# A change to a kernel

A Trainium2 kernel in raw Bass. Each change is traced through the code before it is run; then its result is given, and at the end why.

## The inputs

The reference program's inputs, by name, type and shape:

~~~text
x: float32 [32, 100, 256]
ctx_1024: float32 [32, 361, 256]
L0_xattn_Wq: float32 [256, 256]
L0_xattn_bq: float32 [256]
L0_xattn_Wkv: float32 [256, 512]
L0_xattn_bkv: float32 [512]
L0_ffn_centroids: float32 [8, 256]
L0_ffn_ln_g: float32 [8, 256]
L0_ffn_ln_b: float32 [8, 256]
L0_ffn_w1: float32 [8, 1024, 256]
L0_ffn_b1: float32 [8, 1024]
L0_ffn_w2: float32 [8, 256, 1024]
L0_ffn_b2: float32 [8, 256]
L1_xattn_Wq: float32 [256, 256]
L1_xattn_bq: float32 [256]
L1_xattn_Wk: float32 [256, 256]
L1_xattn_bk: float32 [256]
L1_xattn_Wv: float32 [256, 256]
L1_xattn_bv: float32 [256]
L1_xattn_Wo: float32 [256, 256]
L1_xattn_bo: float32 [256]
L1_xattn_g0: float32 [256]
L1_xattn_b0: float32 [256]
L1_xattn_g1: float32 [256]
L1_xattn_b1: float32 [256]
L1_ffn_Wg: float32 [8, 256]
L1_ffn_W1: float32 [8, 1024, 256]
L1_ffn_b1: float32 [8, 1024]
L1_ffn_Wo: float32 [256, 512]
L1_ffn_bo: float32 [256]
~~~

## The kernel

This version passes the check below. Parts that the changes do not touch are left out, as marked.

~~~python
from contextlib import ExitStack
import concourse.bass as bass
from concourse import mybir
ALU = mybir.AluOpType
ACT = mybir.ActivationFunctionType
F32 = mybir.dt.float32
BF16 = mybir.dt.bfloat16
F32R = mybir.dt.float32r
I32 = mybir.dt.int32
AX_X = mybir.AxisListType.X
NB, LQ, LK, D = 32, 100, 361, 256
DC = D // 128
LKP = LK + LK % 2
# ... lines 14 to 27 left out
KEPT = {"before": [LQ, LQ], "ones": [128, 128], "run": [128, E, NB], "pref": [LQ, E], "tile_no": [128, NTMAX],
        "tok_no": [LQ, 1], "ident": [128, 128]}
class Batch:
    def __init__(self, r, p, low):
        self.r, self.p, self.low = r, p, low
# ... lines 33 to 40 left out
def fixed(b):
    return Batch(b // 2, b % 2, b)
# ... lines 43 to 45 left out
def run_steps(engine, step):
    def peeled(t):
        step(fixed(t + 2).plus(-2), 0 <= t + 1 < NB, t + 2 < NB, 0 <= t < NB, 0 <= t - 1 < NB)
# ... lines 49 to 63 left out
        self.engine, self.sem, self.base, self.n = engine, sem, 0, 0
# ... lines 65 to 72 left out
def attention(nc, layer, t, env):
    H = 16 if layer == 0 else 8
    HD = D // H
    HT = ROWS // HD
    PER = DC * HT
    VW = 32 if layer == 0 else 64
    HG = 128 // VW
    NG = H // HG
    NP = H // 2
# ... lines 82 to 88 left out
    def place(pos):
        r, t = pos // PER, pos % PER
        return slice(ROWS * r, ROWS * r + ROWS), t // HT, t % HT
# ... lines 92 to 94 left out
    POS = {head_at(pos): pos for pos in range(H)}
    sems = []
    with ExitStack() as ctx:
        def sb(name, shape, dt=F32):
            return ctx.enter_context(nc.sbuf_tensor(tag + name, shape, dt))
        def sem(name):
            return stage_semaphore(nc, sems, tag + name)
        wq = sb("wq", [128, DC, D])
        bq = sb("bq", [128, DC])
        bk = sb("bk", [128, DC])
        bvb = sb("bvb", [LQ, D])
        ident = sb("ident", [128, 128])
# ... lines 107 to 112 left out
        ct = [sb(f"ct{p}", [128, DC, LKP]) for p in range(2)]
        ch = [sb(f"ch{p}", [128, DC, LKP], F32R) for p in range(2)]
        cl = [sb(f"cl{p}", [128, DC, LKP], F32R) for p in range(2)]
        wkh, wkl, wvh, wvl = (sb(n, [128, DC, D], F32R) for n in ("wkh", "wkl", "wvh", "wvl"))
# ... lines 117 to 126 left out
        V = [sb(f"V{p}", [128, 3, H, VW]) for p in range(2)]
        mx = sb("mx", [LQ, H], BF16)
        mxr = sb("mxr", [LQ, DC, 128], BF16)
        mxT = sb("mxT", [128, DC, LQ], BF16)
        MXM = sb("MXM", [128, DC, HT, LQ], BF16) if layer == 0 else mxT[:].unsqueeze(2)
        Pr = sb("Pr", [128, 3, H * LQ])
        wk, wv = (Pr[:, k, 0:DC * D].rearrange("p (c d) -> p c d", c=DC) for k in range(2))
        avs = sb("avs", [128, NG, LQ])
        oT = avs
        rs = sb("rs", [LQ, H])
        o = sb("o", [LQ, D])
        st = sb("st", [LQ, 6])
        NL = 2 if layer == 0 else 4
        APPLIED = (0, 1) if layer == 0 else (0, 3)
        mv = [sb(f"mv{k}", [LQ, 2]) for k in range(NL)]
        ve = [sb(f"ve{k}", [LQ, 1]) for k in range(NL)]
        rstd = [sb(f"rstd{k}", [LQ, 2 if layer == 0 and k == 1 else 1]) for k in range(NL)]
        nmr = [sb(f"nmr{k}", [LQ, 1]) for k in range(NL)]
        if layer == 0:
            xp = sb("xp", [LQ, D])
            var2 = sb("var2", [LQ, 1])
            rstd2 = sb("rstd2", [LQ, 1])
        keep = sb("keep", [LQ, D])
        rows = sb("rows", [128, DC, E])
        if layer == 1:
            wo = sb("wo", [128, DC, D])
            g0b, b0b, g1b, b1b, bob = (sb(n, [LQ, D]) for n in ("g0b", "b0b", "g1b", "b1b", "bob"))
            qtok = [sb(f"qtok{p}", [LQ, D]) for p in range(2)]
            o1 = sb("o1", [LQ, D])
            o2 = sb("o2", [LQ, D])
            o3 = sb("o3", [LQ, D])
            yg = [sb(f"yg{p}", [LQ, D]) for p in range(2)]
            gidx = [sb(f"gidx{p}", [LQ, 1], I32) for p in range(2)]
        ST = ctx.enter_context(nc.psum_tensor(tag + "ST", [128, GROUPS, 512], F32))
        SM = ctx.enter_context(nc.psum_tensor(tag + "SM", [128, 2, 512], F32))
# ... lines 162 to 167 stand in the diff
        cl_ready = sem("cl_ready")
        AFF = (RC + DC) * LQ
        loaded = sem("loaded")
        rest_loaded = sem("rest_loaded")
        xp_ready = sem("xp_ready")
        x_loaded = sem("x_loaded")
        x_rest_loaded = sem("x_rest_loaded")
        ct_loaded = [sem(f"ct_loaded{p}") for p in range(2)]
        pads_set = sem("pads_set")
        xh_ready = sem("xh_ready")
        xT_ps = sem("xT_ps")
        xT_sb = sem("xT_sb")
        q_ps = sem("q_ps")
        k_ps = sem("k_ps")
        v_ps = sem("v_ps")
        qf_ready = sem("qf_ready")
        q_hi_ready = sem("q_hi_ready")
        q_lo_ready = sem("q_lo_ready")
        ql_ready = sem("ql_ready")
        kt_ready = sem("kt_ready")
        kl_ready = sem("kl_ready")
        qm_ready = sem("qm_ready")
        k_evac = sem("k_evac")
# ... lines 191 to 205 left out
        var_ready = [sem(f"var_ready{k}") for k in range(NL)]
        rstd_ready = [sem(f"rstd_ready{k}") for k in range(NL)]
        nmr_ready = [sem(f"nmr_ready{k}") for k in range(NL)]
        var2_ready = sem("var2_ready")
        rstd2_ready = sem("rstd2_ready")
        attended_ready = sem("attended_ready")
        x_done = sem("x_done")
        qtok_biased = sem("qtok_biased")
        bias_ready = sem("bias_ready")
        keep_ready = sem("keep_ready")
        keep_stored = sem("keep_stored")
        x_stored = sem("x_stored")
        w1_loaded = sem("w1_loaded")
        dve_own = [sem(f"dve_own{k}") for k in range(3)]
        dve_turns = sem("dve_turns")
        pool_turns = env["pool_turns"]
        o1_ready = sem("o1_ready")
        o3_ready = sem("o3_ready")
        x3_ready = sem("x3_ready")
        oT_ps = sem("oT_ps")
        oT_sb = sem("oT_sb")
        wo_ps = sem("wo_ps")
        wo_used = sem("wo_used")
# ... lines 229 to 235 stand in the diff
        if layer == 0:
            rest += [(env["kept"][n], t[n]) for n in KEPT]
        if layer == 1:
            rest += [(wo, t["wo"])]
            rest += [(w, t[n].partition_broadcast(LQ))
                     for w, n in ((g0b, "g0"), (b0b, "b0"), (g1b, "g1"), (b1b, "b1"), (bob, "bo"))]
        FIRST_LOADED = 16 * len(first)
        REST_LOADED = 16 * len(rest)
        block = ctx.enter_context(nc.Block())
        @block.sync
        def _(sp):
# ... lines 247 to 252 stand in the diff
                sp.wait_ge(keep_ready, b.count(1, 1))
                sp.dma_start(t["keep"][bass.ds(b.at * LQ, LQ), :], keep[:]).then_inc(keep_stored, 16)
                if layer == 1:
# ... lines 256 to 265 stand in the diff
            for dst, src in rest:
                sp.dma_start(dst[:], src).then_inc(rest_loaded, 16)
            if layer == 0:
                sp.dma_start(X[0:LQ, 4:NB], t["x"][4:NB].rearrange("b q d -> q b d")).then_inc(x_rest_loaded, 16)
            for b in range(2, AHEAD):
                load(fixed(b))
            with sp.Fori(0, E) as i:
                for p in range(2):
                    load(Batch(i, p, p).plus(AHEAD))
                    store(Batch(i, p, p))
                sp.dma_start(env["w1"][:, bass.ds(i, 1)].rearrange("p o c f -> p (o c f)"),
                             t["w1"][:, bass.ds(i, 1)].rearrange("p o c f -> p (o c f)")).then_inc(w1_loaded, 16)
            with sp.Fori(E, (NB - 6) // 2) as i:
                for p in range(2):
                    load(Batch(i, p, p).plus(AHEAD))
                    store(Batch(i, p, p))
            for b in range(NB - 6, NB):
                if b + AHEAD < NB:
                    load(fixed(b + AHEAD))
                store(fixed(b))
            sp.wait_ge(keep_stored, 16 * NB)
            if layer == 1:
                sp.wait_ge(x_stored, 16 * NB)
            sp.wait_ge(w1_loaded, 16 * E)
        @block.tensor
        def _(pe):
# ... lines 292 to 296 left out
            def project_k(b, h):
# ... lines 298 to 301 left out
                summed(M1[:, 0:LKP], [(w(wkh), x(ch)), (w(wkh), x(cl)), (w(wkl), x(ch))]).then_inc(k_ps, 1)
            def project_v(b, kt, M, c0):
# ... lines 304 to 308 left out
                return summed(M[0:n, c0:c0 + D], [(x(ch), w(wvh)), (x(ch), w(wvl)), (x(cl), w(wvh))])
            def first_k(b):
                pe.wait_ge(cl_ready, b.count(1, 1))
                project_k(b, 0)
            def front(b):
# ... lines 314 to 318 left out
                for c in range(DC):
                    last = nc.tensor.transpose(M0[:, c * LQ:(c + 1) * LQ], xh[:, c * 128:(c + 1) * 128],
                                               ident[0:LQ, 0:LQ])
# ... lines 322 to 324 left out
            def project(b):
                pe.wait_ge(xT_sb, b.count(1, 1))
                for h in range(DC):
                    for c in range(DC):
                        last = nc.tensor.matmul(M0[:, h * LQ:(h + 1) * LQ], wq[:, c, h * 128:(h + 1) * 128],
# ... lines 330 to 335 left out
            def project_first(b):
                pe.wait_ge(qf_ready, b.count(1, 1))
                last = project_v(b, 0, M0, 0)
                if layer == 1:
                    for c in range(DC):
                        last = nc.tensor.transpose(M0[0:LQ, D + c * 128:D + (c + 1) * 128], qf[:, c, :], ident[:])
                last.then_inc(v_ps, 1)
            def score_rows(b, j):
# ... lines 344 to 347 left out
                for half in range(2):
                    rows, chunk, m = place(half * NP + j)
                    last = nc.tensor.matmul(SM[0:LQ, half, 0:LKP], QM[b.p][rows, chunk, m, :], KT[b.p][rows, chunk, :],
# ... lines 351 to 379 left out
            def values(b, kt):
                n = KTILES[kt][1]
                pe.wait_ge(exp_done, b.count(NS, kt + 1))
                for g in range(NG):
                    for j in range(HG):
                        h = g * HG + j
                        last = nc.tensor.matmul(M0[VW * j:VW * (j + 1), g * LQ:(g + 1) * LQ],
                                                V[b.p][0:n, kt, h, :], Pr[0:n, kt, POS[h] * LQ:(POS[h] + 1) * LQ],
                                                start=(kt == 0 and g == 0), stop=(kt == 2 and g == NG - 1))
                return last
            def out_transposes(b, out, routed):
                if out:
                    pe.wait_ge(o1_ready, b.count(1, 1))
                    for c in range(DC):
                        last = nc.tensor.transpose(M1[:, c * LQ:(c + 1) * LQ], o1[:, c * 128:(c + 1) * 128],
                                                   ident[0:LQ, 0:LQ])
                if routed:
                    src = keep if layer else xp
                    pe.wait_ge(xp_ready if layer == 0 else keep_ready, b.count(1, 1 - LAG))
                    for c in range(DC):
                        last = nc.tensor.transpose(M1[:, (RC + c) * LQ:(RC + c + 1) * LQ],
                                                   src[:, c * 128:(c + 1) * 128], ident[0:LQ, 0:LQ])
# ... lines 402 to 420 left out
            def start_k(nxt, nxt2, prev, tail):
# ... lines 422 to 424 left out
                first_k(nxt2)
            def step(b, fr, ahead, back, tail):
                nxt, nxt2, prev = b.plus(1), b.plus(2), b.plus(-1)
                def rows_of(*pairs):
# ... lines 429 to 439 left out
                rows_of(*((0,), ())[layer])
# ... lines 441 to 443 left out
                rows_of(*((1,), (0,))[layer])
                if back:
                    scores(b, 1)
                rows_of(*((2,), (1,))[layer])
                if back:
                    free_m0(nxt, fr)
                    values(b, 0)
                rows_of(*((3,), ())[layer])
                if back:
                    scores(b, 2)
                rows_of(*((4,), (2,))[layer])
                if tail:
                    if fr:
                        pe.wait_ge(v_evac, nxt.count(2, 1))
                    out_transposes(prev, layer == 1, prev.low >= LAG)
                if back:
                    values(b, 1)
                rows_of(*((5,), ())[layer])
                if tail:
                    out_product(prev, layer == 1, prev.low >= LAG)
                if back:
                    values(b, 2).then_inc(av_ps, 1)
                rows_of(*((6,), (3,))[layer])
                if ahead:
                    start_k(nxt, nxt2, prev, tail)
                rows_of(*((7,), ())[layer])
                if back:
                    pe.wait_ge(avs_copied, b.count(1, 1))
# ... lines 472 to 479 stand in the diff
            if layer == 1:
                for b in (NB, NB + 1):
                    pe.wait_ge(wo_used, b)
                    out_transposes(fixed(b), False, True)
                    out_product(fixed(b), False, True)
        @block.scalar
        def _(act):
            def copy_k(b, h):
                act.wait_ge(kl_ready, b.count(1))
                act.wait_ge(k_ps, b.count(2, h + 1))
                nc.scalar.activation(KF[:, h, :], M1[:, 0:LKP], ACT.Identity, bias=bk[:, h:h + 1]
                                     ).then_inc(k_evac, 1)
            def split_k(b):
                act.wait_ge(k_evac, b.count(2, 2))
                if b.low >= 2:
                    act.wait_ge(st_ps, b.count(NS, -NS))
                nc.scalar.activation(KT[b.p][:], KF[:], ACT.Copy).then_inc(kt_ready, 1)
                act.wait_ge(qf_ready, b.count(1, 1))
                if layer == 0:
                    nc.scalar.activation(q_hi[:], qf[:], ACT.Copy).then_inc(q_hi_ready, 1)
                else:
                    nc.scalar.activation(QM[b.p][:, :, 0, :], qf[:], ACT.Copy).then_inc(qm_ready, 1)
            def high_context(b):
                act.wait_ge(ct_loaded[b.p], b.r * 16 + 16)
                if b.low >= 2:
                    act.wait_ge(v_ps, b.count(2, -2))
                nc.scalar.activation(ch[b.p][:], ct[b.p][:], ACT.Copy).then_inc(ch_ready, 1)
            def copy_v(b, kt, M, c0):
                n = KTILES[kt][1]
                return nc.scalar.activation(V[b.p][0:n, kt, :, 0:HD],
                                            M[0:n, c0:c0 + D].rearrange("p (h d) -> p h d", h=H), ACT.Copy)
# ... lines 511 to 538 left out
            def projected(b):
# ... lines 540 to 542 left out
                for h in range(DC):
                    last = nc.scalar.activation(qf[:, h, :], M0[:, h * LQ:(h + 1) * LQ], ACT.Identity,
                                                bias=bq[:, h:h + 1])
# ... lines 546 to 572 left out
            def step(b, fr, ahead, back, tail):
                if fr:
                    front(b.plus(1))
                if ahead:
                    high_context(b.plus(2))
# ... lines 578 to 585 left out
                for s in range(NS):
                    if back:
                        n = KTILES[s][1]
                        act.wait_ge(st_ps, b.count(NS, s + 1))
                        nc.scalar.activation(Pr[0:n, s, :].rearrange("p (r q) -> p r q", r=GROUPS),
                                             ST[0:n, :, 0:PER * LQ], ACT.Exp, scale=SCALE).then_inc(exp_done, 1)
                    if fr and s == 0:
                        values_out(b.plus(1))
                    if tail and layer == 0 and s == 1:
                        attended_rows(b.plus(-1))
                    if tail and s == 2:
                        prev = b.plus(-1)
                        copy_out(prev, 0, RC + DC if prev.low >= LAG else DC)
                    if tail and layer == 0 and s == 2:
                        kept(b.plus(-1))
                    if ahead and s == 2:
                        input_rows(b.plus(2))
                if back:
                    act.wait_ge(av_ps, b.count(1, 1))
                    act.wait_ge(avt_ps, b.count(1))
                    nc.scalar.activation(avs[:], M0[:, 0:NG * LQ].rearrange("p (g q) -> p g q", g=NG), ACT.Copy
                                         ).then_inc(avs_copied, 1)
                if ahead:
# ... lines 609 to 619 stand in the diff
            run_steps(act, step)
            if layer == 1:
                copy_out(fixed(NB), DC, 2 * DC)
                kept(fixed(NB - 1))
                copy_out(fixed(NB + 1), DC, 2 * DC)
        @block.gpsimd
        def _(pool):
            def wait_apart():
                pool.sem_inc(pool_turns, 1)
            def power(k, b):
                pool.wait_ge(var_ready[k], b.count(1, 1))
                if k in APPLIED:
                    pool.wait_ge(xh_ready if k == 0 else keep_ready, b.count(1))
                n = rstd[k].shape[1]
                nc.gpsimd.tensor_tensor(rstd[k][:], ve[k][:].to_broadcast([LQ, n]), powers[:, 0:n], ALU.pow
                                        ).then_inc(rstd_ready[k], 1)
                if k in APPLIED:
                    pool.wait_ge(rstd_ready[k], b.count(1, 1))
                    wait_apart()
                    if layer == 0 and k == 1:
                        nc.gpsimd.tensor_scalar(var2[:], mv[k][:, 1:2], rstd[k][:, 1:2], LN_EPS, ALU.mult, ALU.add
                                                ).then_inc(var2_ready, 1)
                    nc.gpsimd.tensor_scalar(nmr[k][:], mv[k][:, 0:1], rstd[k][:, 0:1], -1.0, ALU.mult, ALU.mult
# ... lines 643 to 682 left out
            def low_parts(b):
# ... lines 684 to 686 left out
                nc.gpsimd.tensor_tensor(KL[b.p][:], KF[:], KT[b.p][:], ALU.subtract).then_inc(kl_ready, 1)
                if layer == 0:
# ... lines 689 to 691 left out
                    nc.gpsimd.tensor_tensor(qf[:], qf[:], q_hi[:], ALU.subtract).then_inc(q_lo_ready, 1)
            def low_context(b):
                pool.wait_ge(ch_ready, b.count(1, 1))
                if b.low >= 2:
                    pool.wait_ge(v_ps, b.count(2, -2))
                nc.gpsimd.tensor_tensor(cl[b.p][:], ct[b.p][:], ch[b.p][:], ALU.subtract).then_inc(cl_ready, 1)
            def masked_low(b):
                if b.low >= 1:
                    pool.wait_ge(st_ps, b.count(NS))
                if layer == 1:
                    pool.wait_ge(qm_ready, b.count(1, 1))
                    nc.gpsimd.tensor_tensor(QL[:, :, 0, :], qf[:], QM[b.p][:, :, 0, :], ALU.subtract
# ... lines 704 to 706 left out
                nc.gpsimd.tensor_tensor(
                    QL[:], qf[:].unsqueeze(2).to_broadcast([128, DC, HT, LQ]),
                    mask[:].unsqueeze(1).unsqueeze(3).to_broadcast([128, DC, HT, LQ]), ALU.mult).then_inc(ql_ready, 1)
            def masked_max(b):
# ... lines 711 to 713 left out
                nc.gpsimd.tensor_tensor(
                    MXM[:], mxT[:].unsqueeze(2).to_broadcast([128, DC, HT, LQ]),
                    mask_bf[:].unsqueeze(1).unsqueeze(3).to_broadcast([128, DC, HT, LQ]), ALU.mult).then_inc(mxm_ready, 1)
# ... lines 717 to 720 left out
            def step(b, fr, ahead, back, tail):
# ... lines 722 to 735 left out
                if ahead and layer == 1:
                    if tail:
                        pool.wait_ge(o1_ready, prev.count(1, 1))
                    low_context(nxt2)
# ... lines 740 to 742 left out
                    power(0, nxt2)
                if ahead and layer == 0:
                    low_context(nxt2)
                if tail and layer == 0:
                    attended_twice(prev)
                if ahead and layer == 1 and nxt2.low + 1 < NB:
                    gather_rows(nxt2.plus(1))
                if fr:
                    masked_low(nxt)
                if ends:
                    power(3, prev2)
                if fr and layer == 0:
                    value_bias(nxt)
                if fr and layer == 1:
                    query_bias(nxt)
                if ahead and layer == 1 and nxt2.low + 1 < NB:
                    gather(nxt2.plus(1))
                if back and layer == 1:
                    queries_added(b)
            if layer == 1:
                for b in range(2):
                    gather_rows(fixed(b))
                    gather(fixed(b))
# ... lines 766 to 773 stand in the diff
                nc.gpsimd.memset(V[p][:, :, :, HD:HD + 1], 1.0)
            if layer == 0:
                nc.gpsimd.tensor_copy(mask_bf[:], mask[:])
# ... lines 777 to 783 stand in the diff
                power(2, fixed(NB - 1))
                residual1(fixed(NB - 1))
                power(3, fixed(NB - 1))
        @block.vector
        def _(dve):
            V_ = nc.vector
            link = Links(dve, dve_own[0])
            def wait_apart():
                dve.sem_inc(dve_turns, 1)
            def norm_stats(k, b, src):
                moments(src)
                variance(k, b)
            def moments(src):
                wait_apart()
                link.counted(V_.bn_stats(st[:], src))
            def variance(k, b):
                link.settled()
                if k in APPLIED:
                    dve.wait_ge(nmr_ready[k], b.count(1))
                wait_apart()
                link(V_.bn_aggr(mv[k][:], st[:]))
                V_.tensor_scalar(ve[k][:], mv[k][:, 1:2], LN_EPS, None, ALU.add).then_inc(var_ready[k], 1)
            def rstd_of(k, b):
# ... lines 807 to 809 left out
            def input_stats(b):
                if layer == 1:
                    dve.wait_ge(yg_loaded[b.p], b.r * 16 + 16)
                    V_.scalar_tensor_tensor(xrow(b), yg[b.p][:], env["alpha"][:, bass.ds(b.at, 1)], xrow(b),
                                            ALU.mult, ALU.add).then_inc(x2_done, 1)
                    dve.wait_ge(x2_done, b.count(1, 1))
                norm_stats(0, b, xrow(b))
            def masked_queries(b):
# ... lines 818 to 820 left out
                V_.tensor_tensor(
                    QM[b.p][:], qf[:].unsqueeze(2).to_broadcast([128, DC, HT, LQ]),
                    mask[:].unsqueeze(1).unsqueeze(3).to_broadcast([128, DC, HT, LQ]), ALU.mult).then_inc(qm_ready, 1)
            def maxima(b, j):
# ... lines 825 to 827 left out
                pair = mx[:].rearrange("q (half j) -> q half j", half=2)[:, :, j]
                V_.tensor_reduce(pair, SM[0:LQ, :, 0:LK], AX_X, ALU.max
                                 ).then_inc(max_done, 1)
            def repeat_max(b):
                dve.wait_ge(max_done, b.count(NP, NP))
                dve.wait_ge(mxT_ps, b.count(1))
                for c in range(DC):
                    heads = mx[:].rearrange("q (r c m) -> q c r m", r=GROUPS, c=DC)[:, c]
                    out = mxr[:, c, :].rearrange("q (r m d) -> q r m d", r=GROUPS, d=HD)
                    last = V_.tensor_copy(out, heads.unsqueeze(3).to_broadcast([LQ, GROUPS, HT, HD]))
                last.then_inc(mxr_ready, 1)
            def normalise(b):
# ... lines 840 to 842 left out
                mm = ST[0:LQ, 0, :].rearrange("q (h w) -> q h w", h=H)
                link(V_.reciprocal(rs[:], mm[:, :, HD]))
                V_.tensor_tensor(o[:].rearrange("q (h d) -> q h d", h=H), mm[:, :, 0:HD],
                                 rs[:].unsqueeze(2).to_broadcast([LQ, H, HD]), ALU.mult).then_inc(norm_read, 1)
# ... lines 847 to 857 left out
            def scaled(out, k, src, gain):
                return V_.scalar_tensor_tensor(out, src, mv[k][:, 0:1], gain, ALU.subtract, ALU.mult)
            def shifted(out, k, shift):
                return V_.scalar_tensor_tensor(out, out, rstd[k][:], shift, ALU.mult, ALU.add)
# ... lines 862 to 911 left out
            def step1(b, fr, ahead, back, tail):
                nxt, nxt2, prev, prev2 = b.plus(1), b.plus(2), b.plus(-1), b.plus(-2)
                ends = tail and prev2.low >= 0
                if tail:
                    residual(prev)
                    residual_stats(prev)
                for j in range(NP):
                    if fr:
                        maxima(nxt, j)
                    if tail and j == 0:
                        tail1a(prev)
                        tail1c(prev)
                    if ends and j == 2:
                        end1(prev2, 0)
                    if ahead and j == 2:
                        input_stats(nxt2)
                    if tail and j == 2:
                        take_product(prev, True, prev.low >= 2)
                    if ends and j == 2:
                        end1(prev2, 1)
                if fr:
                    repeat_max(nxt)
                if back:
                    normalise(b)
# ... lines 936 to 944 stand in the diff
            input_stats(fixed(0))
            run_dve(dve, step, link, dve_own, OWN_PER_ROUND[layer])
            if layer == 1:
                end1(fixed(NB - 1), 0)
                end1(fixed(NB - 1), 1)
                take_product(fixed(NB), False, True)
                take_product(fixed(NB + 1), False, True)
    end_stage(nc, sems)
def run_dve(dve, step, link, own, per):
    def peeled(t):
        step(fixed(t + 2).plus(-2), 0 <= t + 1 < NB, t + 2 < NB, 0 <= t < NB, 0 <= t - 1 < NB)
    for t in range(-1, LOOP_FROM):
        peeled(t)
    with dve.Fori(LOOP_FROM // 2, LOOP_TO // 2) as i:
        link.sem, link.base, link.n = own[1], (i - LOOP_FROM // 2) * per, 0
        for p in range(2):
            step(Batch(i, p, LOOP_FROM + p), True, True, True, True)
        assert link.n == per, link.n
    link.sem, link.base, link.n = own[2], 0, 0
    for t in range(LOOP_TO, NB + 1):
        peeled(t)
OWN_PER_ROUND = (10, 24)
def routing(nc, layer, t, env):
    NT = (NT0, NT1)[layer]
# ... lines 969 to 971 left out
    with ExitStack() as ctx:
        def sb(name, shape, dt=F32):
            return ctx.enter_context(nc.sbuf_tensor(tag + name, shape, dt))
        def sem(name):
            return stage_semaphore(nc, sems, tag + name)
        before, ones, run, pref, tile_no, tok_no, ident = (env["kept"][n] for n in KEPT)
# ... lines 978 to 995 left out
        tile_b = sb("tile_b", [LQ, NB], BF16)
        row_b = sb("row_b", [LQ, NB], BF16)
        seqs = sb("seqs", [LQ, 2, NB], BF16)
        in_row = [sb("in_row0", [LQ, 128, NB], BF16)]
        in_tile = [sb("in_tile0", [LQ, 3, NT, NB], BF16)]
        if layer == 0:
            rows_of = sb("rows_of", [LQ, 128, NB], BF16)
            tiles_of = sb("tiles_of", [LQ, NT, NB], BF16)
        else:
            spare = env["high"][0:LQ, EARLY:E].rearrange("q e c f -> q (e c f)").bitcast(BF16)
            ends = [0, 128 * NB, 128 * NB + NT * NB, 2 * 128 * NB + NT * NB, 2 * 128 * NB + 4 * NT * NB]
            rows_of, tiles_of, row1, tile1 = (spare[:, a:z] for a, z in zip(ends, ends[1:]))
            rows_of, row1 = (v.rearrange("q (r b) -> q r b", b=NB) for v in (rows_of, row1))
            tiles_of = tiles_of.rearrange("q (j b) -> q j b", b=NB)
            in_row.append(row1)
            in_tile.append(tile1.rearrange("q (a j b) -> q a j b", a=3, b=NB))
# ... lines 1012 to 1018 left out
        loaded = sem("loaded")
# ... lines 1020 to 1029 left out
        slots_ready = sem("slots_ready")
        listed = sem("listed")
        high_ready = sem("high_ready")
        consts = [(rows_of, t["rows_of"]), (tiles_of, t["tiles_of"][:, 0:NT]), (seqs, t["seqs"])]
# ... lines 1034 to 1036 left out
        def _(sp):
            for dst, src in consts:
                sp.dma_start(dst[:], src).then_inc(loaded, 16)
# ... lines 1040 to 1042 left out
                sp.wait_ge(by_seq_ready, 1)
                sp.dma_start(t["lists"].rearrange("k b q -> b k q"), by_seq[:]).then_inc(by_seq_stored, 16)
                sp.wait_ge(by_seq_stored, 16)
                sp.dma_start(env["flat"][:], t["lists"].rearrange("k b q -> k (b q)").rearrange(
                    "k (p i) -> p k i", i=FLAT)).then_inc(flat_loaded, 16)
                sp.wait_ge(flat_loaded, 16)
        @block.scalar
        def _(act):
            act.wait_ge(act_ready, 1)
            if layer == 0:
                nc.scalar.activation(env["alpha"][:], top[:], ACT.Sigmoid).then_inc(act_done, 1)
            else:
                nc.scalar.activation(pr[:], w[:], ACT.Exp).then_inc(act_done, 1)
                for e in range(EARLY):
                    nc.scalar.activation(env["high"][:, e], env["w1"][:, e], ACT.Copy).then_inc(high_ready, 1)
                act.wait_ge(flat_ps, 1)
                nc.scalar.activation(by_seq[:].rearrange("b k q -> b (k q)"), PS[0:NB, 3, 0:4 * LQ], ACT.Copy
                                     ).then_inc(by_seq_ready, 1)
        @block.tensor
        def _(pe):
            pe.wait_ge(mask_ready, 1)
            nc.tensor.matmul(PS[0:LQ, 0, 0:BE], before[:], MM[:].rearrange("q b e -> q (b e)"),
                             start=True, stop=True)
# ... lines 1066 to 1072 stand in the diff
                        last = nc.tensor.transpose(PS[0:NB, 3, a * LQ:(a + 1) * LQ], by_token[:, a, :],
# ... lines 1074 to 1079 stand in the diff
            last.then_inc(listed, 1)
        @block.vector
        def _(dve):
            V_ = nc.vector
            link = Links(dve, own)
            def over_e(x):
                return x[:].unsqueeze(2).to_broadcast([x.shape[0], x.shape[1], E])
            def over_b(x, n):
                return x[0:n, :].unsqueeze(1).to_broadcast([n, NB, E])
            def tiles_and_experts():
                link(V_.tensor_tensor(cmp2[:], tile_no[:].unsqueeze(2).to_broadcast([128, NTMAX, E]),
                                      tend[:].unsqueeze(1).to_broadcast([128, NTMAX, E]), ALU.is_ge))
                link(V_.tensor_reduce(fl[:], cmp2[:], AX_X, ALU.add))
                link(V_.tensor_scalar(fl[:], fl[:], float(E - 1), None, ALU.min))
                link(V_.tensor_copy(env["tile_e"][:], fl[:]))
            def first_max(k, src):
                link(V_.tensor_reduce(top[:], src, AX_X, ALU.max))
                link(V_.tensor_tensor(w[:], src, over_e(top), ALU.is_equal))
                link(V_.tensor_tensor(w[:], w[:], over_b(pref, LQ), ALU.mult))
                link(V_.tensor_reduce(den[:], w[:], AX_X, ALU.max))
                link(V_.tensor_tensor(M[k][:], w[:], over_e(den), ALU.is_equal))
            if layer == 0:
                first_max(0, AFF[:])
                V_.tensor_copy(top[:], top[:]).then_inc(act_ready, 1)
                V_.tensor_copy(MM[:], M[0][:]).then_inc(mask_ready, 1)
            else:
                link(V_.tensor_reduce(top[:], AFF[:], AX_X, ALU.max))
                V_.tensor_tensor(w[:], AFF[:], over_e(top), ALU.subtract).then_inc(act_ready, 1)
# ... lines 1108 to 1110 left out
                link(V_.tensor_tensor(pr[:], pr[:], over_e(den), ALU.mult))
                first_max(0, pr[:])
                link(V_.tensor_copy(val[0][:], top[:]))
                link(V_.scalar_tensor_tensor(pr[:], M[0][:], -2.0, pr[:], ALU.mult, ALU.add))
# ... lines 1115 to 1121 left out
                for k in range(2):
                    V_.tensor_tensor(by_token[:, 2 + k, :], val[k][:], den[:], ALU.mult).then_inc(flat_ready, 1)
                dve.wait_ge(flat_ready, 2)
            dve.wait_ge(counted, 1)
            link(V_.tensor_copy(tot[:].rearrange("p e b -> p b e"), PS[:, 1, 0:BE].rearrange("p (b e) -> p b e", e=E)))
            link(V_.tensor_tensor_scan(upto[:].rearrange("p e b -> p (e b)"), run[:].rearrange("p e b -> p (e b)"),
                                       tot[:].rearrange("p e b -> p (e b)"), 0.0, ALU.mult, ALU.add))
            link(V_.tensor_scalar(count[:], upto[:, :, NB - 1], 127.0, None, ALU.add))
            link(V_.tensor_scalar(ntile[:], count[:], 7, None, ALU.logical_shift_right))
            link(V_.tensor_tensor_scan(tend[:], ones[:, 0:E], ntile[:], 0.0, ALU.mult, ALU.add))
            link(V_.tensor_tensor(tbase[:], tend[:], ntile[:], ALU.subtract))
            link(V_.tensor_scalar(tbase[:], tbase[:], 128.0, None, ALU.mult))
            link(V_.tensor_tensor(upto[:], upto[:], tot[:], ALU.subtract))
            link(V_.tensor_tensor(pos[:], PS[0:LQ, 0, 0:BE].rearrange("q (b e) -> q b e", e=E),
                                  upto[0:LQ].rearrange("q e b -> q b e"), ALU.add))
            link(V_.tensor_tensor(pos[:], pos[:], over_b(tbase, LQ), ALU.add))
            for k in range(layer + 1):
                link(V_.tensor_tensor(w[:], pos[:], M[k][:], ALU.mult))
                link(V_.tensor_reduce(den[:], w[:], AX_X, ALU.add))
                link(V_.tensor_copy(env["slots"][k][:], den[:]))
                if layer == 1:
                    V_.tensor_copy(by_token[:, k, :], den[:]).then_inc(flat_ready, 1)
                    dve.wait_ge(flat_ready, 3 + k)
                link(V_.tensor_scalar(tile_i[:], env["slots"][k][:], 7, None, ALU.logical_shift_right))
                link(V_.tensor_scalar(row_i[:], env["slots"][k][:], 127, None, ALU.bitwise_and))
                link(V_.tensor_copy(tile_b[:], tile_i[:]))
# ... lines 1148 to 1162 stand in the diff
                    dve.wait_ge(high_ready, e + 1)
                    V_.tensor_tensor(env["low"][:, e], env["w1"][:, e], env["high"][:, e], ALU.subtract
                                     ).then_inc(env["split"], 1)
                dve.wait_ge(high_ready, EARLY)
            dve.wait_ge(listed, 1)
            link(V_.tensor_copy(seq_f[:], PS[:, 2, 0:NT]))
            if layer == 1:
                link(V_.tensor_scalar(second[:], seq_f[:], float(NB), None, ALU.is_ge))
                link(V_.scalar_tensor_tensor(seq_f[:], second[:], float(-NB), seq_f[:], ALU.mult, ALU.add))
            link(V_.tensor_copy(tok_f[:], PS[:, 2, NT:2 * NT]))
            link(V_.scalar_tensor_tensor(tok_f[:], seq_f[:], float(LQ), tok_f[:], ALU.mult, ALU.add))
            link(V_.tensor_copy(env["toks"][:, 0:NT], tok_f[:]))
            if layer == 0:
                dve.wait_ge(act_done, 1)
    end_stage(nc, sems)
def expert_tiles(nc, t, env):
    NT = NT0
    G = FC
    SECOND = 16 * len(env["second"])
    tag = "e0_"
    sems = []
    with ExitStack() as ctx:
        def sb(name, shape, dt=F32):
            return ctx.enter_context(nc.sbuf_tensor(tag + name, shape, dt))
        def sem(name):
            return stage_semaphore(nc, sems, tag + name)
        w1 = env["w1"]
        ident = sb("ident", [128, 128])
# ... lines 1191 to 1219 left out
        small = [(ident, t["ident"]), (lng, t["lng"]), (lnb, t["lnb"]), (b1, t["b1"]),
# ... lines 1221 to 1237 left out
        def _(pool):
            def gather(j, first):
                if not first:
# ... lines 1241 to 1253 left out
        def _(pe):
            def rows(j, first):
                pe.wait_ge(rows_loaded, j * 16 + 16)
                if not first:
                    pe.wait_ge(xT_ready, j)
                for c in range(DC):
                    last = nc.tensor.transpose(PX[:, c * 128:(c + 1) * 128], xs[:, c * 128:(c + 1) * 128], ident[:])
                last.then_inc(x_ps, 1)
            def up(j, first):
                e = expert_of(pe, j)
                pe.wait_ge(xT_ready, j + 1)
                if not first:
# ... lines 1266 to 1271 left out
            def turn(j, first):
                pe.wait_ge(h_ready, j + 1)
                if not first:
                    pe.wait_ge(hT_act, j)
                    pe.wait_ge(hT_dve, j)
                for g in range(G):
                    last = nc.tensor.transpose(PT[:, g // 4, g % 4, :], hs[:, g * 128:(g + 1) * 128], ident[:])
                last.then_inc(hT_ps, 1)
            def down(j, first):
# ... lines 1281 to 1283 left out
                if not first:
# ... lines 1285 to 1309 left out
        def _(act):
            def tile(j, first):
                act.wait_ge(h_ps, j + 1)
                if not first:
# ... lines 1314 to 1318 left out
                if not first:
# ... lines 1320 to 1329 left out
        def _(dve):
            V_ = nc.vector
            def columns(j, first):
                e = expert_of(dve, j)
                dve.wait_ge(x_ps, j + 1)
                if not first:
                    dve.wait_ge(h_ps, j)
                for c in range(DC):
                    a = V_.tensor_scalar(xT[:, c, :], PX[:, c * 128:(c + 1) * 128],
                                         lng[:, bass.ds(e * DC + c, 1)], lnb[:, bass.ds(e * DC + c, 1)],
                                         ALU.mult, ALU.add)
                a.then_inc(xT_ready, 1)
            def hidden(j, first):
                e = expert_of(dve, j)
                dve.wait_ge(hT_ps, j + 1)
                if not first:
# ... lines 1346 to 1378 left out
def gated_tiles(nc, t, env):
    NT = NT1
# ... lines 1381 to 1386 left out
    with ExitStack() as ctx:
        def sb(name, shape, dt=F32):
            return ctx.enter_context(nc.sbuf_tensor(tag + name, shape, dt))
        def sem(name):
            return stage_semaphore(nc, sems, tag + name)
        w1, high, low, b1, ident = env["w1"], env["high"], env["low"], env["second_buf"], env["kept"]["ident"]
# ... lines 1393 to 1476 left out
        def _(pool):
            def gather(j, p, first):
                if not first:
# ... lines 1480 to 1506 left out
        def _(pe):
            def rows(j, p, r, first):
                pe.wait_ge(rows_loaded[p], r * 16 + 16)
                if not first:
                    pe.wait_ge(xT_ready, j)
                for c in range(DC):
                    last = nc.tensor.transpose(PX[:, c * 128:(c + 1) * 128], xs[p][:, c * 128:(c + 1) * 128], ident[:])
# ... lines 1514 to 1542 left out
            def turn(b, p, low):
# ... lines 1544 to 1546 left out
                for g in range(G):
                    last = nc.tensor.transpose(PT[:, g * 128:(g + 1) * 128], comb[p][:, g * 128:(g + 1) * 128], ident[:])
# ... lines 1549 to 1567 left out
        def _(act):
            def sigmoid(j, first):
                act.wait_ge(sig_in, j + 1)
                if not first:
                    act.wait_ge(h_ready, j)
                nc.scalar.activation(sg[:], ab[:, GH:F], ACT.Sigmoid).then_inc(sig_done, 1)
            def high_columns(j, p, first):
                act.wait_ge(x_ps, j + 1)
                if not first:
# ... lines 1577 to 1619 left out
        def _(dve):
            V_ = nc.vector
            def columns(j, p, first):
                dve.wait_ge(xT_high, j + 1)
                if not first:
                    dve.wait_ge(h_ps, j - 1)
                V_.tensor_tensor(xTl[p][:].rearrange("p c q -> p (c q)"), PX[:, 0:D],
                                 xTh[p][:].rearrange("p c q -> p (c q)"), ALU.subtract).then_inc(xT_ready, 1)
            def split(e):
                if e >= EARLY:
                    dve.wait_ge(high_ready, e + 1 - EARLY)
                V_.tensor_tensor(low[:, e], w1[:, e], high[:, e], ALU.subtract).then_inc(env["split"], 1)
            def biased(j, p, first):
# ... lines 1633 to 1635 left out
                if not first:
# ... lines 1637 to 1639 left out
            def gated(j, p, r, first):
                dve.wait_ge(h_read, j + 1)
                dve.wait_ge(sig_done, j + 1)
                if not first:
                    dve.wait_ge(g_stored[p], r * 16)
                V_.tensor_tensor(hs[p][:], ab[:, 0:GH], sg[:], ALU.mult).then_inc(h_ready, 1)
            def shifted(b, p, r):
                dve.wait_ge(xr_loaded[p], r * 16 + 16)
                dve.sem_inc(dve_turns, 1)
                V_.scalar_tensor_tensor(xr[p][:], b2[:], ssum[:, bass.ds(b, 1)], xr[p][:], ALU.mult, ALU.add
# ... lines 1650 to 1673 left out
            def combine(b, p, r, far):
# ... lines 1675 to 1678 left out
                V_.scalar_tensor_tensor(comb[p % 2][:], GR[p][:, 0, :], share0[:, bass.ds(b, 1)], GR[p][:, 1, :],
                                        ALU.mult, ALU.add).then_inc(comb_ready, 1)
# ... lines 1681 to 1702 left out
def program(nc, t):
# ... lines 1704 to 1708 left out
    with ExitStack() as ctx:
# ... lines 1710 to 1724 left out
        consts = {n: t[n] for n in (*KEPT, "rows_of", "tiles_of", "seqs")}
        for layer in range(2):
# ... lines 1727 to 1733 left out
            with ExitStack() as inner:
# ... lines 1735 to 1737 left out
                else:
                    second = X[:].rearrange("p b d -> p (b d)").rearrange("p (e f) -> p e f", e=E)
                    env["second"] = [(second, mine["b1"].partition_broadcast(128))]
                    env["high"] = inner.enter_context(nc.sbuf_tensor("w1_high", [128, E, DC, F], F32R))
                    env["low"] = nc.alloc_sbuf_tensor_at("w1_low", [128, E, DC, F], F32R, offset=env["w1_at"])
                    env["split"] = inner.enter_context(nc.semaphore("w1_split"))
                env["second_buf"] = second
                env["second_loaded"] = inner.enter_context(nc.semaphore(f"second_loaded{layer}"))
# ... lines 1746 to 1752 left out
def constants():
# ... lines 1754 to 1757 left out
    half = mybir.dt.np(BF16)
    each = np.ones((LQ, 1, NB), half)
    return {
        "ident": np.eye(128, dtype=np.float32),
# ... lines 1762 to 1766 left out
        "rows_of": np.arange(128).astype(half)[None, :, None] * each,
        "tiles_of": np.arange(NTMAX).astype(half)[None, :, None] * each,
        "seqs": np.arange(2 * NB).astype(half).reshape(1, 2, NB) * np.ones((LQ, 1, 1), half),
        "tok_no": q[:, None].astype(np.float32),
# ... lines 1771 to 1814 left out
~~~

## The check

Each version is built for the chip and then run in the instruction-level simulator with its race detector on. The run must end, and the outputs must be finite and agree with the reference within bounds. A version can fail by a data race, a semaphore race, a deadlock, NaN or inf, wrong values, a read of memory that it has not written, or a refusal by the build. The simulator fills memory that was never written with NaN and refuses most reads of bytes that still belong to an earlier tile. The race detector takes semaphore waits and drains, with what follows from them, as order. Queue order serves between TensorE's matmuls and transposes, except in the row-tile case below; on another engine it does not order a compute instruction's write after an earlier compute instruction's read, whatever the distance. It also counts as data races, when nothing orders them, two engines on one PSUM bank and 32-partition quadrant, reads included; two matmuls from different row tiles of one tiling mode into one bank and quadrant; and two Pool instructions in which different Q7 cores both read or both write the same 16 partitions, the cores being counted from each operand's start partition. A wait on an engine's compute instruction covers its earlier compute instructions. Most reads of SBUF or PSUM bytes last written under another tensor's name are refused, padding included.

## Change 1, to the kernel above

~~~diff
--- before.py
+++ after.py
@@ -162,6 +162,8 @@
         M0 = ctx.enter_context(nc.psum_tensor(tag + "M0", [128, 512], F32))
         M1 = ctx.enter_context(nc.psum_tensor(tag + "M1", [128, 512], F32))
         wk_loaded = sem("wk_loaded")
+        wv_loaded = sem("wv_loaded")
+        first_low = sem("first_low")
         w_high = sem("w_high")
         w_split = sem("w_split")
         ch_ready = sem("ch_ready")
@@ -229,7 +231,7 @@
         yg_loaded = [sem(f"yg_loaded{p}") for p in range(2)]
         x2_done = sem("x2_done")
         gidx_ready = sem("gidx_ready")
-        first = [(bq, t["bq"]), (bk, t["bk"]), (ident, t["ident"]), (wq, t["wq"]), (wv, t["wv"])]
+        first = [(bq, t["bq"]), (bk, t["bk"]), (ident, t["ident"]), (wq, t["wq"])]
         if layer == 0:
             first += [(mask, t["mask"])]
         rest = [(bvb, t["bv"].partition_broadcast(LQ)), (rows, t["rows"])]
@@ -247,6 +249,8 @@
             def load(b):
                 if b.low >= 2:
                     sp.wait_ge(cl_ready, b.count(1, -1))
+                if b.low == 2:
+                    sp.wait_ge(first_low, 1)
                 sp.dma_start(ct[b.p][:], t["ctx"][bass.ds(b.at, 1)].rearrange("o p c k -> p (o c) k")
                              ).then_inc(ct_loaded[b.p], 16)
             def store(b):
@@ -256,10 +260,11 @@
                     sp.wait_ge(x3_ready, b.count(1, 1))
                     sp.dma_start(t["x_rows"][bass.ds(b.at * LQ, LQ), :],
                                  X[0:LQ, bass.ds(b.at, 1), :].rearrange("q o d -> q (o d)")).then_inc(x_stored, 16)
+            sp.dma_start(wk, t["wk"]).then_inc(wk_loaded, 16)
+            load(fixed(0))
+            sp.dma_start(wv, t["wv"]).then_inc(wv_loaded, 16)
             if layer == 0:
                 sp.dma_start(X[0:LQ, 0:4], t["x"][0:4].rearrange("b q d -> q b d")).then_inc(x_loaded, 16)
-            sp.dma_start(wk, t["wk"]).then_inc(wk_loaded, 16)
-            load(fixed(0))
             for dst, src in first:
                 sp.dma_start(dst[:], src).then_inc(loaded, 16)
             load(fixed(1))
@@ -472,8 +477,10 @@
                     for g in range(NG):
                         last = nc.tensor.transpose(ST[0:LQ, 0, g * 128:(g + 1) * 128], avs[:, g, :], ident[:])
                     last.then_inc(avt_ps, 1)
+            pe.wait_ge(w_split, 1)
+            pe.wait_ge(first_low, 1)
+            first_k(fixed(0))
             pe.wait_ge(w_split, 2)
-            first_k(fixed(0))
             pe.wait_ge(loaded, FIRST_LOADED)
             pe.wait_ge(pads_set, 4)
             run_steps(pe, step)
@@ -609,11 +616,12 @@
                     copy_k(b.plus(2), 0)
                 if layer == 1 and tail and b.plus(-2).low >= 0:
                     kept(b.plus(-2))
-            act.wait_ge(loaded, FIRST_LOADED)
             act.wait_ge(wk_loaded, 16)
             nc.scalar.activation(wkh[:], wk, ACT.Copy).then_inc(w_high, 1)
+            high_context(fixed(0))
+            act.wait_ge(wv_loaded, 16)
             nc.scalar.activation(wvh[:], wv, ACT.Copy).then_inc(w_high, 1)
-            high_context(fixed(0))
+            act.wait_ge(loaded, FIRST_LOADED)
             act.wait_ge(pads_set, 4)
             copy_k(fixed(0), 0)
             input_rows(fixed(0))
@@ -766,8 +774,10 @@
             nc.gpsimd.memset(powers[:, 0:1], -0.5)
             nc.gpsimd.memset(powers[:, 1:2], -1.0)
             nc.gpsimd.memset(ones_bf[:], 1.0).then_inc(pads_set, 1)
-            for p in range(2):
-                nc.gpsimd.memset(V[p][:], 0.0).then_inc(pads_set, 1)
+            nc.gpsimd.memset(V[0][:], 0.0).then_inc(pads_set, 1)
+            pool.wait_ge(ch_ready, 1)
+            nc.gpsimd.tensor_tensor(cl[0][:, 1], ct[0][:, 1], ch[0][:, 1], ALU.subtract).then_inc(cl_ready, 1)
+            nc.gpsimd.memset(V[1][:], 0.0).then_inc(pads_set, 1)
             pool.wait_ge(loaded, FIRST_LOADED)
             pool.wait_ge(pads_set, 3)
             for p in range(2):
@@ -777,7 +787,6 @@
             nc.gpsimd.tensor_scalar(neg_ident[:], ident[0:LQ, 0:LQ], -1.0 / HD, 0.0, ALU.mult, ALU.add
                                     ).then_inc(pads_set, 1)
             pool.wait_ge(pads_set, 4)
-            low_context(fixed(0))
             power(0, fixed(0))
             run_steps(pool, step)
             if layer == 1:
@@ -936,9 +945,12 @@
                 if tail:
                     tail1b(prev)
             step = (step0, step1)[layer]
+            dve.wait_ge(w_high, 1)
+            V_.tensor_tensor(wkl[:], wk, wkh[:], ALU.subtract).then_inc(w_split, 1)
+            dve.wait_ge(ch_ready, 1)
+            V_.tensor_tensor(cl[0][:, 0], ct[0][:, 0], ch[0][:, 0], ALU.subtract).then_inc(first_low, 1)
             dve.wait_ge(loaded, FIRST_LOADED)
             dve.wait_ge(w_high, 2)
-            V_.tensor_tensor(wkl[:], wk, wkh[:], ALU.subtract).then_inc(w_split, 1)
             V_.tensor_tensor(wvl[:], wv, wvh[:], ALU.subtract).then_inc(w_split, 1)
             if layer == 0:
                 dve.wait_ge(x_loaded, 16)
@@ -1066,7 +1078,7 @@
             nc.tensor.matmul(PS[:, 1, 0:BE], ones[0:LQ, :], MM[:].rearrange("q b e -> q (b e)"),
                              start=True, stop=True).then_inc(counted, 1)
             for k in range(layer + 1):
-                pe.wait_ge(slots_ready, k + 1)
+                pe.wait_ge(slots_ready, 2 * k + 1)
                 if k == 1:
                     pe.wait_ge(flat_ready, 4)
                     for a in range(4):
@@ -1074,6 +1086,8 @@
                                                    ident[0:LQ, 0:LQ])
                     last.then_inc(flat_ps, 1)
                 for b in range(NB):
+                    if b == NB // 2:
+                        pe.wait_ge(slots_ready, 2 * k + 2)
                     last = nc.tensor.matmul(PS[:, 2, 0:2 * NT], in_row[k][:, :, b],
                                             in_tile[k][:, 0:2, :, b].rearrange("q a j -> q (a j)"),
                                             start=(k == 0 and b == 0), stop=(k == layer and b == NB - 1))
@@ -1148,15 +1162,18 @@
                 link(V_.tensor_copy(row_b[:], row_i[:]))
                 if k == 0:
                     dve.wait_ge(loaded, 16 * len(consts))
-                link(V_.tensor_tensor(in_row[k][:], rows_of[:],
-                                      row_b[:].unsqueeze(1).to_broadcast([LQ, 128, NB]), ALU.is_equal))
-                link(V_.tensor_tensor(in_tile[k][:, 2], tiles_of[:],
-                                      tile_b[:].unsqueeze(1).to_broadcast([LQ, NT, NB]), ALU.is_equal))
-                V_.tensor_tensor(in_tile[k][:, 0], in_tile[k][:, 2],
-                                 seqs[:, k, :].unsqueeze(1).to_broadcast([LQ, NT, NB]), ALU.mult)
-                V_.tensor_scalar(in_tile[k][:, 1], in_tile[k][:, 2], tok_no[:], None, ALU.mult
-                                 ).then_inc(slots_ready, 1)
-                dve.wait_ge(slots_ready, k + 1)
+                for half in range(2):
+                    H = NB // 2
+                    bs = slice(half * H, half * H + H)
+                    link(V_.tensor_tensor(in_row[k][:, :, bs], rows_of[:, :, bs],
+                                          row_b[:, bs].unsqueeze(1).to_broadcast([LQ, 128, H]), ALU.is_equal))
+                    link(V_.tensor_tensor(in_tile[k][:, 2, :, bs], tiles_of[:, :, bs],
+                                          tile_b[:, bs].unsqueeze(1).to_broadcast([LQ, NT, H]), ALU.is_equal))
+                    V_.tensor_tensor(in_tile[k][:, 0, :, bs], in_tile[k][:, 2, :, bs],
+                                     seqs[:, k, bs].unsqueeze(1).to_broadcast([LQ, NT, H]), ALU.mult)
+                    V_.tensor_scalar(in_tile[k][:, 1, :, bs], in_tile[k][:, 2, :, bs], tok_no[:], None, ALU.mult
+                                     ).then_inc(slots_ready, 1)
+                dve.wait_ge(slots_ready, 2 * k + 2)
             tiles_and_experts()
             if layer == 1:
                 for e in range(LISTED):
~~~

### Trace

1. The hunks, in order.
 - Attention semaphores: `wv_loaded` and `first_low` are added.
 - `first`: loses `(wv, t["wv"])`.
 - `load`: gains a wait on `first_low` when `b.low == 2`.
 - SP prologue: the order becomes wk, ct[0], wv, then X (layer 0), then `first`.
 - PE prologue: waits `w_split` 1 and `first_low` 1, runs `first_k`, then waits `w_split` 2.
 - ACT prologue: the order becomes wkh, ch[0], wvh, and the `loaded` wait comes later.
 - Pool prologue: V[0] memset, half of cl[0] (`[:, 1]`), V[1] memset. `low_context(fixed(0))` goes.
 - DVE prologue: wkl and `cl[0][:, 0]` run before the `loaded` wait.
 - Routing PE: thresholds `2 * k + 1` and `2 * k + 2` on `slots_ready`, the second at b = 16.
 - Routing DVE: `in_row` and `in_tile` are built in two halves of 16 sequences.

2. DMA counts. `FIRST_LOADED = 16 * len(first)` follows the shorter list, so taking wv out keeps `loaded` exact. wv has its own semaphore, raised by one DMA to 16 and waited for at 16. `wv` is already an access pattern into `Pr[:, 1, 0:512]`, and the new call passes it bare, as wk is passed. Pr holds 1600 or 800 elements per tile row, so 512 fit in either layer.

3. Do wkh and wkl read loaded data? ACT waits `wk_loaded` 16, writes wkh and raises `w_high` to 1. DVE waits `w_high` 1 and computes `wk - wkh`. The wk DMA is ordered through ACT's wait. For wvl, DVE waits `w_high` 2, which comes from wvh, and that follows ACT's wait on `wv_loaded`. Both increments of `w_high` come from ACT, whose queue is strict FIFO by the Trainium skill's ScalarE/VectorE queue rule. A wait at 1 is therefore met by the first. `w_split` is likewise raised only by DVE, wkl first.

4. Did ACT's early work need the `loaded` wait? wkh, ch[0] and wvh use `ACT.Copy` with no bias tensor, and read wk, ct[0] and wv. The first reader of bk is `copy_k`, which follows `act.wait_ge(loaded, FIRST_LOADED)`. qf, through bq, comes later still. DVE's wkl and cl half read nothing from `first` either.

5. cl[0] before its first read. Column block 1: Pool waits `ch_ready` 1, subtracts, and raises `cl_ready` to 1. Block 0: DVE waits `ch_ready` 1, subtracts, and raises `first_low` to 1. Each reads ct[0], whose load ACT awaited in `high_context(fixed(0))` with `ct_loaded[0]` at 16. The halves are 362 elements each and disjoint. PE waits `first_low` 1, then `cl_ready` 1 inside `first_k`, so both halves are ordered before the matmuls. `project_k` needs wkh, wkl, ch and cl. wkl comes by `w_split` 1, and wkh through DVE's wait on `w_high`. The V weights are needed only in `run_steps`, after `w_split` 2.

6. Can a later write overtake the DVE half's reads and write?
 - ct[0]: rewritten by `load(fixed(2))`, which waits `cl_ready` at 2 - 1 = 1 and `first_low` 1. That closes both halves' reads. If the low-2 batch is the one in the loop, the wait is repeated on a semaphore that stays at 1 and costs nothing.
 - ch[0]: rewritten by `high_context` of batch 2, which waits `v_ps` at 2·2 - 2 = 2. PE reaches that only after `first_low` and `cl_ready`.
 - cl[0]: rewritten by `low_context` of batch 2, behind the same `v_ps` 2, so the write after DVE's write is also ordered.
 - wk and wv in Pr: overwritten by the exponentials behind `st_ps`. PE raises that after `w_split` 2.

7. Does removing `low_context(fixed(0))` shift a count? The Pool half raises `cl_ready` by exactly one, in its place. At t = -1, `low_context(nxt2)` handles batch 1, waits `ch_ready` 2 and brings `cl_ready` to 2. A batch count of b + 1 stays right in the middle and at 31. DVE's half raises only `first_low`, so `cl_ready` has one writer.

8. Pool neighbours. `pads_set` goes 1 (ones_bf), 2 (V[0]), 3 (V[1]), then 4 (neg_ident). The wait for 3 stands before `V[p][:, :, :, HD:HD + 1]` is set to 1.0, so the overlapping memsets are ordered. V[0], V[1] and cl[0] all start at partition 0 over 128 partitions, so each Q7 core keeps its own 16. The subtract has SBUF operands, legal on Pool, with the f32r output form used before. On DVE, wkl, cl half and wvl have both inputs starting in quadrant 0, and their outputs are disjoint.

9. Is there a cycle at the start? Pool waits `ch_ready`, ACT waits `wk_loaded` and `ct_loaded[0]`, and SP issues both first with no wait. SP's first conditional wait is `load(fixed(2))`, after all the attention weights. It needs Pool's and DVE's halves, which need only ACT. ACT's `copy_k(fixed(0), 0)` needs `pads_set` 4 and `k_ps` 1. Neither depends on ACT beyond what it has issued. `pads_set` 4 needs `loaded`, whose DMAs precede that conditional wait. The chain closes.

10. Routing slices. H = 16 and bs is 0:16 then 16:32. `in_row[k][:, :, bs]` is [100, 128, 16], and the broadcast of `row_b[:, bs]` matches. `in_tile[k][:, 2, :, bs]`, `tiles_of[:, :, bs]` and `seqs[:, k, bs]` broadcast give [100, NT, 16]. All stay at three dimensions, start partition 0, bf16 with unit inner step. The two halves cover all 32 sequences. The layer 1 views are patterns over `high` with b innermost, so the slices mean the same there. The local name H is not read by `over_e` or `over_b`.

11. `slots_ready` values: k = 0 gives 1 then 2, k = 1 gives 3 then 4. PE waits 1 at b = 0, 2 at b = 16, 3 at k = 1, 4 at its b = 16. At 1, in_row half 0 and plane 2 were linked. Plane 0 comes before the incrementing plane-1 instruction on DVE, and a wait on an instruction covers its earlier ones. PE at b = 0..15 reads `in_row[k][:, :, b]` and planes 0 and 1 at b, while DVE may be writing b = 16..31. Is that a race? The ranges interleave every 64 bytes, with the low 32 bytes for half 0 and the high 32 for half 1. No byte is shared. The same holds for DVE's own half 1 against half 0's unlinked last two instructions.

12. Next k. `dve.wait_ge(slots_ready, 2 * k + 2)` sits after the half loop, so the last plane writes end before scratch is reused. `tile_b` and `row_b` are read by linked instructions only. `in_row[1]` and `in_tile[1]` are separate buffers, so PE finishing k = 0 late is harmless.

13. PSUM in the overlap. PE writes bank 2 of PS from b = 0 while DVE works wholly in SBUF. DVE's reads of banks 0 and 1 are linked and earlier, and its bank 2 read waits `listed`, set after the last matmul. The new wait mid-group changes no `start` flag: start is only at k = 0, b = 0. The transposes go to bank 3 as before, and `flat_ready` 4 depends on nothing PE does after slot 3.

14. Weighing. No fault was followed to a failure. The riskiest new access is DVE's read of `ct[0][:, 0]` and `ch[0][:, 0]` beside the later reload. `sp.wait_ge(first_low, 1)` closes ct, and `pe.wait_ge(first_low, 1)`, through `v_ps`, closes ch and cl. Next is PE reading half 0 while DVE fills half 1 of interleaved rows, closed by the disjoint `bs` bytes. The remaining doubt lies in left-out routing lines, should one wait on `slots_ready`. The forecast is a pass.

Verdict before the run: it passes the check (chance of passing: 90 in 100).

### Result

The version passed the check. It also gave the right result on a Trainium2 chip.

## Why change 1 passed

A near version failed with a data race:

~~~text
RaceCondition: Single-core race (core 0)
WRITE(a0_ct0) without proper synchronization with prior op READ(a0_ct0) which is DVE instruction #2, but this WRITE is only synchronized with DVE instructions through #0. The current op is SDMA packets on HWDGE queue of SP (qSPDynamicHW) engines 0,1,2,3,4,5,6,7,8,9,10,11,12,13,14,15 (#20 on engine 0).
Prior Instruction I-3716 : DVE TensorTensor wait:S[a0_ch_ready]>=1 out=[dt.float32r@a0_cl0_set:[[724, 128], [1, 362]]] in=[dt.float32@a0_ct0_set:[[724, 128], [1, 362]], dt.float32r@a0_ch0_set:[[724, 128], [1, 362]]] op=AluOpType.subtract  update:S[a0_first_low]++1
[cut]
~~~

From that version to this one:

~~~diff
--- before.py
+++ after.py
@@ -250,4 +250,6 @@
                 if b.low >= 2:
                     sp.wait_ge(cl_ready, b.count(1, -1))
+                if b.low == 2:
+                    sp.wait_ge(first_low, 1)
                 sp.dma_start(ct[b.p][:], t["ctx"][bass.ds(b.at, 1)].rearrange("o p c k -> p (o c) k")
                              ).then_inc(ct_loaded[b.p], 16)
~~~

The riskiest point is `ct[0]`. The change splits the first subtraction: Pool computes `cl[0][:, 1]` and raises `cl_ready`, while DVE computes `cl[0][:, 0]` and raises only `first_low`. The reload of `ct[0]` for batch 2 previously waited on `cl_ready` alone, at `b.count(1, -1)` = 1. That covered the whole old read, but now covers Pool's half only. `if b.low == 2: sp.wait_ge(first_low, 1)` covers DVE's half.

The near version lacks exactly those two lines. Its message names the pair: an SP-queue DMA write of `a0_ct0` against I-3716, the DVE subtract that waits `ch_ready` 1, reads 362 elements of `ct0` and updates `first_low`. The write was ordered with DVE only through #0, while the read is #2. The rule is in the check and the message: a write needs order, by semaphore waits or drains and what follows from them, after every earlier reader on another engine. The Trainium skill also makes ordering before a DMA a wait on the issuing sequencer.

`ch[0]` and `cl[0]` need no such line. Their rewrites wait `v_ps` 2, which PE reaches only after `pe.wait_ge(first_low, 1)`. The routing halves touch disjoint `bs` ranges, with `slots_ready` at 1, 2, 3 and 4. The near version on a chip: not run.

The trace in hindsight. The forecast was right. Step 6 decided it: it took both halves' reads of `ct[0]` and closed them with `cl_ready` 1 and `first_low` 1, the second being the very wait that the near version lacks. Step 14 named the same access as the riskiest. The recounts hold: 362 elements per half, 2·2 - 2 = 2 for `v_ps`, `pads_set` 1 to 4, and `slots_ready` 1 to 4. The doubt left in step 14 about unprinted waits on `slots_ready` is settled by the pass. Step 6 left open whether batch 2 is loaded before or inside the loop, since `AHEAD` is not printed; the wait serves either case.

To carry over. When one engine's read of a buffer is split over two engines, list every later overwrite of each operand and check that its waits cover both readers, since the old semaphore counts only one of them.
